# A change to a kernel

A Trainium2 kernel in Tile for eight cores. Each change is traced through the code before it is run; then its result is given, and at the end why.

## The inputs

From the reference program:

~~~python
kernel_name = 'mk_xattn_ffn_d2_seqx_r8_ca89b7'
~~~

The reference program's inputs, by name, type and shape, before any split over the cores:

~~~text
x: bfloat16 [64, 128, 128]
fside_BxSxS_0: bfloat16 [64, 128, 128]
ctx_1024: bfloat16 [64, 120, 128]
L0_xattn_Wq: bfloat16 [128, 128]
L0_xattn_bq: bfloat16 [128]
L0_xattn_Wk: bfloat16 [128, 128]
L0_xattn_bk: bfloat16 [128]
L0_xattn_Wv: bfloat16 [128, 128]
L0_xattn_bv: bfloat16 [128]
L0_xattn_Wp: bfloat16 [128, 128]
L0_xattn_bp: bfloat16 [128]
L0_ffn_wqkv: bfloat16 [24, 128]
L0_ffn_w1: bfloat16 [8, 704, 128]
L0_ffn_w2: bfloat16 [8, 128, 352]
L1_xattn_W_q: bfloat16 [128, 128]
L1_xattn_b_q: bfloat16 [128]
L1_xattn_W_k: bfloat16 [128, 128]
L1_xattn_b_k: bfloat16 [128]
L1_xattn_W_v: bfloat16 [128, 128]
L1_xattn_b_v: bfloat16 [128]
L1_xattn_W_o: bfloat16 [128, 128]
L1_xattn_b_o: bfloat16 [128]
L1_ffn_Wg: bfloat16 [8, 128]
L1_ffn_bg: bfloat16 [8]
L1_ffn_W1: bfloat16 [8, 64, 128]
L1_ffn_W2: bfloat16 [8, 128, 64]
~~~

## The kernel

This version passes the check below.

~~~python
from concourse import mybir
F32 = mybir.dt.float32
BF = mybir.dt.bfloat16
F16 = mybir.dt.float16
FR = mybir.dt.float32r
ACT = mybir.ActivationFunctionType
ALU = mybir.AluOpType
AX = mybir.AxisListType
EP = mybir.EngineType
NB = 8
S = 128
D = 128
SM = 120
H = 16
E0 = 8
F0 = 352
CAP = 64
SPIN = 368
EPS = 1e-5
SC = 8 ** -0.5
SHIFT = 6.0
FCH = [(0, 128), (128, 128), (224, 128)]
def input_shard_spec():
    b = (("core_a", "core_b", "hbm"), None, None)
    return {"x": b, "fside_BxSxS_0": b, "ctx_1024": b}
def kernel(tc, ins, outs):
    nc = tc.nc
    V, A, G, T, SY = nc.vector, nc.scalar, nc.gpsimd, nc.tensor, nc.sync
    out = outs[0]
    with (
        tc.sbuf_pool(name="cst", bufs=1) as cp,
        tc.sbuf_pool(name="wk", bufs=2) as wp,
        tc.psum_pool(name="pS", bufs=2) as pS,
        tc.psum_pool(name="pO", bufs=2) as pO,
        tc.psum_pool(name="pM", bufs=2) as pM,
    ):
        xin = [cp.tile([S, 4, D], BF, name="xin%d" % h) for h in range(2)]
        cxi = cp.tile([SM, NB, D], BF, name="cxi")
        wq = cp.tile([D, D], BF, name="wq")
        wk = cp.tile([D, D], BF, name="wk")
        wv = cp.tile([D, D], BF, name="wv")
        wpj = cp.tile([D, D], BF, name="wpj")
        brows = cp.tile([128, D], BF, name="brows")
        wrt = cp.tile([32, D], BF, name="wrt")
        fsT = cp.tile([D, NB, S], BF, name="fsT")
        cxT = cp.tile([D, NB, SM], BF, name="cxT")
        w1T = cp.tile([D, E0, 2 * F0], BF, name="w1T")
        w2T = cp.tile([128, 3, E0, D], BF, name="w2T")
        be = cp.tile([2, D], BF, name="be")
        warm1 = cp.tile([128, 1], F32, name="warm1")
        l1T = cp.tile([D, 4, D], BF, name="l1T")
        u1T = cp.tile([D, 4, 128], BF, name="u1T")
        u2T = cp.tile([128, 4, D], BF, name="u2T")
        junk = cp.tile([128, 512], BF, name="junk")
        V.memset(junk[:], 0.0)
        V.memset(brows[:], 0.0)
        V.memset(warm1[:], 0.0)
        A.activation(warm1[:], warm1[:], ACT.Exp)
        def row(eng, i, n, w=D, dst=brows):
            eng.dma_start(out=dst[i:i + 1, 0:w], in_=ins[n][:].rearrange("(o d) -> o d", o=1))
        def tload(dst, src):
            SY.dma_start_transpose(out=dst, in_=src)
        SY.dma_start(out=xin[0][:, 0, :], in_=ins["x"][0, :, :])
        SY.dma_start(out=xin[0][:, 1:4, :], in_=ins["x"][1:4, :, :].rearrange("b p d -> p b d"))
        A.dma_start(out=wk[:], in_=ins["L0_xattn_Wk"][:, :])
        A.dma_start(out=wq[:], in_=ins["L0_xattn_Wq"][:, :])
        row(A, 0, "L0_xattn_bq", dst=be)
        row(A, 1, "L0_xattn_bk", dst=be)
        tload(fsT[:].rearrange("d b q -> d (b q)"), ins["fside_BxSxS_0"][:, :, :].rearrange("b p d -> (b p) d"))
        A.dma_start(out=wv[:], in_=ins["L0_xattn_Wv"][:, :])
        tload(cxT[:].rearrange("d b q -> d (b q)"), ins["ctx_1024"][:, :, :].rearrange("b p d -> (b p) d"))
        SY.dma_start(out=cxi[:], in_=ins["ctx_1024"][:, :, :].rearrange("b p d -> p b d"))
        row(SY, 2, "L0_xattn_bv")
        SY.dma_start(out=wpj[:], in_=ins["L0_xattn_Wp"][:, :])
        row(SY, 3, "L0_xattn_bp")
        SY.dma_start(out=xin[1][:], in_=ins["x"][4:8, :, :].rearrange("b p d -> p b d"))
        SY.dma_start(out=wrt[0:24, :], in_=ins["L0_ffn_wqkv"][:, :])
        SY.dma_start(out=wrt[24:32, :], in_=ins["L1_ffn_Wg"][:, :])
        for i, n in ((4, "L1_xattn_b_q"), (5, "L1_xattn_b_k"), (6, "L1_xattn_b_v"), (7, "L1_xattn_b_o")):
            row(SY, i, n)
        row(SY, 8, "L1_ffn_bg", 8)
        for i, n in enumerate(["W_k", "W_v", "W_q", "W_o"]):
            tload(l1T[:, (1, 2, 0, 3)[i], :], ins["L1_xattn_" + n][:, :])
        tload(w1T[:].rearrange("d e f -> d (e f)"), ins["L0_ffn_w1"][:, :, :].rearrange("e f d -> (e f) d"))
        for c, (f0, fn) in enumerate(FCH):
            tload(w2T[:fn, c, :, :].rearrange("f e h -> f (e h)"), ins["L0_ffn_w2"][:, :, f0:f0 + fn].rearrange("e h f -> (e h) f"))
        tload(u1T[:].rearrange("d c r -> d (c r)"), ins["L1_ffn_W1"][:, :, :].rearrange("e r d -> (e r) d"))
        u2i = cp.tile([D, E0, 64], BF, name="u2i")
        SY.dma_start(out=u2i[:], in_=ins["L1_ffn_W2"][:, :, :].rearrange("e d r -> d e r"))
        ident = cp.tile([128, 128], BF, name="ident")
        identf = cp.tile([128, 128], F32, name="identf")
        mhalf = cp.tile([128, 4], F32, name="mhalf")
        G.memset(identf[:], 1.0)
        G.affine_select(out=identf[:], in_=identf[:], pattern=[[-1, 128]], compare_op=ALU.is_equal, fill=0.0, base=0, channel_multiplier=1)
        V.memset(mhalf[:], -0.5)
        hmg = cp.tile([128, 4, 4], F32, name="hmg")
        G.memset(hmg[:], 1.0)
        G.affine_select(out=hmg[:], in_=hmg[:], pattern=[[-8, 4], [-32, 4]], compare_op=ALU.is_ge, fill=0.0, base=0, channel_multiplier=1)
        G.affine_select(out=hmg[:], in_=hmg[:], pattern=[[8, 4], [32, 4]], compare_op=ALU.is_ge, fill=0.0, base=7, channel_multiplier=-1)
        V.tensor_copy(ident[:], identf[:])
        hm = cp.tile([128, 4], F32, name="hm")
        V.tensor_reduce(hm[:], hmg[:], axis=AX.X, op=ALU.add)
        vf = cp.tile([S, NB, H, 9], F16, name="vf")
        vc = cp.tile([SM, NB, H, 9], F16, name="vc")
        v1 = cp.tile([SM, NB, H, 9], BF, name="v1")
        wq32 = cp.tile([D, D], F32, name="wq32")
        wp32 = cp.tile([D, D], F32, name="wp32")
        V.tensor_copy(wq32[:], wq[:])
        warm = pS.tile([128, 2, 512], F32, name="S")
        def spin(n):
            for k in range(n):
                T.matmul(warm[:, k % 2, :], lhsT=junk[:, 0:128], rhs=junk[:], start=True, stop=True)
        def tpose(dst, srcs, evac=None, rows=128, cols=128, dt=BF):
            n = len(srcs)
            pt = pM.tile([128, n, 128], dt, name="M")
            idn = ident if dt == BF else identf
            for i, s in enumerate(srcs):
                p = s.shape[0]
                T.transpose(pt[:s.shape[1], i, :p], s, idn[:p, :p])
            (evac or V.tensor_copy)(dst, pt[:rows, :, :cols])
        def ln_norm(src, xn, i0, i1, pool=0):
            n = i1 - i0
            st = wp.tile([128, n, 6], F32, name="st%d" % n)
            mv = wp.tile([128, n, 2], F32, name="mv%d" % n)
            for i in range(n):
                V.bn_stats(st[:, i, :], src[:, i0 + i, :])
            for i in range(n):
                V.bn_aggr(mv[:, i, :], st[:, i, :])
            rs = wp.tile([128, n], F32, name="rs%d" % n)
            nm = wp.tile([128, n], F32, name="nm%d" % n)
            e = G if pool else V
            e.tensor_scalar(rs[:], mv[:, :, 1], EPS, None, op0=ALU.add)
            G.tensor_tensor(rs[:], rs[:], mhalf[:, :n], op=ALU.pow)
            if pool:
                G.tensor_tensor(nm[:], mv[:, :, 0], rs[:], op=ALU.mult)
                G.tensor_scalar(nm[:], nm[:], -1.0, None, op0=ALU.mult)
            else:
                V.scalar_tensor_tensor(nm[:], in0=mv[:, :, 0], scalar=-1.0, in1=rs[:], op0=ALU.mult, op1=ALU.mult)
            for i in range(n):
                e.tensor_scalar(xn[:, i0 + i, :], src[:, i0 + i, :], rs[:, i:i + 1], nm[:, i:i + 1], op0=ALU.mult, op1=ALU.add)
        def make_q(xnT, w, bi, dt, nm, i, pool=False):
            qp = pM.tile([128, 1, S], F32, name="M")
            T.matmul(qp[:, 0, :], lhsT=w, rhs=xnT[:, i, :], start=True, stop=True)
            qb = wp.tile([128, 4, S], dt, name="qb" + nm, tag="qb", bufs=5)
            mb = hm[:].rearrange("p (j o) -> p j o", o=1).to_broadcast([128, 4, S])
            if pool:
                qs = wp.tile([128, 1, S], F32, name="qs")
                if nm == "1":
                    A.activation(qs[:], qp[:], ACT.Identity, bias=bcol[:, bi:bi + 1])
                else:
                    V.tensor_scalar(qs[:], qp[:], bcol[:, bi:bi + 1], None, op0=ALU.add)
                G.tensor_tensor(qb[:], qs[:].to_broadcast([128, 4, S]), mb, op=ALU.mult)
            else:
                V.scalar_tensor_tensor(qb[:], in0=qp[:].to_broadcast([128, 4, S]), scalar=bcol[:, bi:bi + 1], in1=mb, op0=ALU.add, op1=ALU.mult)
            return qb
        def bias_mm(o, i, n, stop=False, start=False, rep=1):
            r = brows[:, :n] if rep == 1 else brows[:, :n].rearrange("p (o n) -> p o n", o=1).to_broadcast([128, rep, n])
            T.matmul(o, lhsT=ident[:, i:i + 1].to_broadcast([128, o.shape[0]]), rhs=r, start=start, stop=stop, skip_group_check=True)
        def v_proj(dst, xT, n, w, bi, hf):
            vp = pM.tile([128, 4, D], F32, name="M")
            bias_mm(vp[:n], bi, D, start=True, rep=4)
            for i in range(4):
                T.matmul(vp[:n, i, :], lhsT=xT[:, 4 * hf + i, :], rhs=w, start=False, stop=True, skip_group_check=True)
            V.tensor_copy(dst[:, 4 * hf:4 * hf + 4, :, 0:8], vp[:n].rearrange("p b (h e) -> p b h e", e=8))
        xr = [cp.tile([S, 4, D], F32, name="xr%d" % h) for h in range(2)]
        xo = [cp.tile([S, 2, D], BF, name="xo%d" % q) for q in range(4)]
        gd = cp.tile([128, 320], BF, name="gd")
        ones = cp.tile([128, 1], BF, name="ones")
        V.memset(ones[:], 1.0)
        flag = cp.tile([1, 1], mybir.dt.int32, name="flag")
        rds = [cp.tile([128, NB, H], F32, name="rd%d" % l) for l in range(2)]
        qbs, pts, ops, ob = {}, {}, {}, [None]
        def score(l, b, k):
            kT, kn, va = KT[l][k // 2]
            if k % 2 == 0:
                pts[l, b, k // 2] = wp.tile([128, H, S], BF if l else F16, name="P%d%d" % (k // 2, l), tag="P%d" % (k // 2))
            P, qb, gg = pts[l, b, k // 2], qbs[l, b], k % 2
            sp = pS.tile([128, 2, 512], F32, name="S")
            for g2 in range(2):
                g = 2 * gg + g2
                T.matmul(sp[:kn, g2, :], lhsT=kT[32 * g:32 * g + 32, b, :], rhs=qb[32 * g:32 * g + 32, :, :].rearrange("p j q -> p (j q)"), start=True, stop=True)
            A.activation(P[:kn, 8 * gg:8 * gg + 8, :].rearrange("p h q -> p (h q)"), sp[:kn, :, :].rearrange("p g n -> p (g n)"), ACT.Exp, scale=SC, bias=0.0 if l else -SHIFT)
        def score_max(l, b):
            kts, qb = KT[l], qbs[l, b]
            for ti in range(len(kts)):
                pts[l, b, ti] = wp.tile([128, H, S], BF if l else F16, name="P%d%d" % (ti, l), tag="P%d" % ti)
            for g in range(4):
                sp = pS.tile([128, 2, 512], F32, name="S")
                s4 = sp[:].rearrange("p t (j k) -> p t j k", j=4)
                mx = wp.tile([128, 2, 4], F32, name="mx")
                for ti, (kT, kn, va) in enumerate(kts):
                    for j in range(4):
                        T.matmul(s4[:, ti, j, :kn], lhsT=qb[32 * g:32 * g + 32, j, :], rhs=kT[32 * g:32 * g + 32, b, :], start=True, stop=True)
                    V.tensor_reduce(mx[:, ti, :], s4[:, ti, :, :kn], axis=AX.X, op=ALU.max)
                if len(kts) == 2:
                    V.tensor_tensor(mx[:, 0, :], mx[:, 0, :], mx[:, 1, :], op=ALU.max)
                u = wp.tile([128, 2, 4, 128], F32, name="u", bufs=1)
                for ti, (kT, kn, va) in enumerate(kts):
                    V.tensor_tensor(u[:, ti, :, :kn], s4[:, ti, :, :kn], mx[:, 0, :].rearrange("p (j o) -> p j o", o=1).to_broadcast([128, 4, kn]), op=ALU.subtract)
                    A.activation(u[:, ti, :, :kn], u[:, ti, :, :kn], ACT.Exp, scale=SC)
                    tpose(pts[l, b, ti][:kn, 4 * g:4 * g + 4, :], [u[:, ti, j, :kn] for j in range(4)], rows=kn, dt=F32)
        def check(l, b0, b1, eng):
            lo, hi = (1e-30, 1e30) if l else (1.0 / 60000.0, 32.0)
            r = rds[l][:, b0:b1, :].rearrange("p b h -> p (b h)")
            n = 16 * (b1 - b0)
            ge, le = wp.tile([128, n], BF, name="ge%d" % n), wp.tile([128, n], BF, name="le%d" % n)
            eng.tensor_scalar(ge[:], r, lo, None, op0=ALU.is_ge)
            eng.tensor_scalar(le[:], r, hi, None, op0=ALU.is_le)
            eng.tensor_tensor(gd[:, 128 * l + 16 * b0:128 * l + 16 * b1], ge[:], le[:], op=ALU.mult)
        def pv(l, b, ti, h0, h1):
            if ti == 0 and h0 == 0 and l:
                ob[0] = pO.tile([128, 512], F32, name="O")
            if ti == 0 and h0 == 0:
                ops[l, b] = ob[0][:, 0:9 * H].rearrange("p (h e) -> p h e", e=9)
            kT, kn, va = KT[l][ti]
            for h in range(h0, h1):
                T.matmul(ops[l, b][:, h, :], lhsT=pts[l, b, ti][:kn, h, :], rhs=va[:kn, b, h, :], start=ti == 0 and h == 0, stop=ti == len(KT[l]) - 1, skip_group_check=True)
        def norm(l, b):
            op, rd = ops[l, b], rds[l][:, b, :]
            V.reciprocal(rd, op[:, :, 8])
            on = wp.tile([128, H, 8], BF if l else F32, name="on%d" % l)
            V.tensor_tensor(on[:], op[:, :, 0:8], rd.rearrange("p (h o) -> p h o", o=1).to_broadcast([128, H, 8]), op=ALU.mult)
            ops[l, b] = on
        def turn(l, b):
            dt = BF if l else F32
            oT = wp.tile([128, 1, 128], dt, name="oT%d" % l)
            tpose(oT[:], [ops[l, b][:].rearrange("p h e -> p (h e)")], dt=dt)
            ops[l, b] = oT
        def proj(l, b):
            hf, i = b // 4, b % 4
            res = xr[hf] if l else xin[hf]
            yp = pM.tile([128, D], F32, name="M")
            bias_mm(yp[:], 7 if l else 3, D, start=True)
            T.matmul(yp[:], lhsT=ops[l, b][:, 0, :], rhs=l1T[:, 3, :] if l else wp32[:], start=False, stop=True, skip_group_check=True)
            V.tensor_tensor(xr[hf][:, i, :], yp[:], res[:, i, :], op=ALU.add)
        def ln_pair(q, dt, pool=0):
            xn = wp.tile([128, 2, D], dt, name="xn" if dt == BF else "xnf")
            ln_norm(xr[q // 2][:, 2 * (q % 2):2 * (q % 2) + 2, :], xn, 0, 2, pool)
            return xn
        def turn_pair(xn, dt):
            xnT = wp.tile([D, 2, S], dt, name="xnT" if dt == BF else "xnTf")
            tpose(xnT[:], [xn[:, i, :] for i in range(2)], dt=dt)
            return xnT
        def top2(lg):
            m8 = wp.tile([128, 2, 8], F32, name="m8")
            for i in range(2):
                V.max(m8[:, i, :], lg[:, i, :])
            t = wp.tile([128, 2, 2], F32, name="gt2")
            V.tensor_tensor(t[:, :, 0], m8[:, :, 0], m8[:, :, 1], op=ALU.subtract)
            A.activation(t[:, :, 0], t[:, :, 0], ACT.Tanh, scale=0.5)
            V.tensor_scalar(t[:, :, 1], t[:, :, 0], -0.5, 0.5, op0=ALU.mult, op1=ALU.add)
            mk = wp.tile([128, 2, 8], BF, name="mk")
            V.tensor_tensor(mk[:], lg[:], m8[:, :, 1:2].to_broadcast([128, 2, 8]), op=ALU.is_ge)
            g = wp.tile([128, 2, 8], F32, name="g")
            V.tensor_tensor(g[:], lg[:], m8[:, :, 0:1].to_broadcast([128, 2, 8]), op=ALU.is_ge)
            V.tensor_tensor(g[:], g[:], t[:, :, 0:1].to_broadcast([128, 2, 8]), op=ALU.mult)
            V.tensor_tensor(g[:], g[:], t[:, :, 1:2].to_broadcast([128, 2, 8]), op=ALU.add)
            gb = wp.tile([128, 2, 8], BF, name="gb")
            V.tensor_tensor(gb[:], g[:], mk[:], op=ALU.mult)
            return mk, gb
        def router(xnT, tanh_exp):
            rp = pM.tile([128, 2, 24], F32, name="M")
            for i in range(2):
                T.matmul(rp[:, i, :], lhsT=xnT[:, i, :], rhs=wrT32[:], start=True, stop=True)
            r = wp.tile([128, 2, 24], F32, name="r")
            V.tensor_copy(r[:], rp[:])
            p = wp.tile([128, 2, 8, 8], F32, name="rp")
            V.tensor_tensor(p[:], r[:, :, 0:8].rearrange("p b (e o) -> p b e o", o=1).to_broadcast([128, 2, 8, 8]),
                            r[:, :, 8:16].rearrange("p b (o j) -> p b o j", o=1).to_broadcast([128, 2, 8, 8]), op=ALU.mult)
            m = wp.tile([128, 2, 8], F32, name="rm")
            V.tensor_reduce(m[:], p[:], axis=AX.X, op=ALU.max)
            V.tensor_tensor(p[:], p[:], m[:].rearrange("p b (e o) -> p b e o", o=1).to_broadcast([128, 2, 8, 8]), op=ALU.subtract)
            pf = p[:].rearrange("p b e j -> p (b e j)")
            if tanh_exp:
                A.activation(pf, pf, ACT.Tanh, scale=0.5)
                u = wp.tile([128, 128], F32, name="rq")
                V.tensor_scalar(u[:], pf, -1.0, 1.0, op0=ALU.mult, op1=ALU.add)
                V.reciprocal(u[:], u[:])
                V.scalar_tensor_tensor(pf, in0=pf, scalar=1.0, in1=u[:], op0=ALU.add, op1=ALU.mult)
            else:
                A.activation(pf, pf, ACT.Exp)
            z = wp.tile([128, 2, 8], F32, name="rs2")
            V.tensor_reduce(z[:], p[:], axis=AX.X, op=ALU.add)
            V.tensor_tensor(p[:], p[:], r[:, :, 16:24].rearrange("p b (o j) -> p b o j", o=1).to_broadcast([128, 2, 8, 8]), op=ALU.mult)
            n = wp.tile([128, 2, 8], F32, name="rn")
            V.tensor_reduce(n[:], p[:], axis=AX.X, op=ALU.add)
            V.reciprocal(z[:], z[:])
            V.tensor_tensor(n[:], n[:], z[:], op=ALU.mult)
            return top2(n)
        xgs, ogTs, hss = {}, {}, {}
        def dispatch(q, tanh_exp, pool, actcopy, late=0):
            hf, o, c = q // 2 + 2 * late, 2 * (q % 2), {}
            if q % 2 == 0:
                xgs[hf] = wp.tile([D, E0, 4, CAP], BF, name="xg")
                ogTs[hf] = wp.tile([128, 4, 4, 128], BF, name="ogT")
            def d0():
                c["xn"] = ln_pair(q, F32, pool)
                c["xb"] = wp.tile([128, 2, D], BF, name="xb")
                G.tensor_copy(c["xb"][:], c["xn"][:])
            def d1():
                c["xnT"] = turn_pair(c["xn"], F32)
            def d2():
                c["mk"], c["gb"] = router(c["xnT"], tanh_exp)
            def d3():
                mk = c["mk"][:].rearrange("p b e -> p (b e)")
                rp = pM.tile([128, 16], F32, name="M")
                T.matmul(rp[:], lhsT=tri[:], rhs=mk, start=True, stop=True)
                rk = wp.tile([128, 16], BF, name="rk")
                V.scalar_tensor_tensor(rk[:], in0=mk, scalar=-192.0, in1=rp[:], op0=ALU.mult, op1=ALU.add)
                if late:
                    V.tensor_scalar(rk[:], rk[:], -float(CAP), None, op0=ALU.add)
                else:
                    V.tensor_scalar(gd[:, 256 + 16 * q:272 + 16 * q], rp[:], CAP - 0.5, None, op0=ALU.is_lt)
                oh = c["oh"] = wp.tile([128, CAP, 16], BF, name="oh")
                V.tensor_tensor(oh[:], iot[:], rk[:].rearrange("p (o b) -> p o b", o=1).to_broadcast([128, CAP, 16]), op=ALU.is_equal)
                og = c["og"] = wp.tile([128, CAP, 16], BF, name="og")
                V.tensor_tensor(og[:], oh[:], c["gb"][:].rearrange("p b e -> p (b e)").rearrange("p (o b) -> p o b", o=1).to_broadcast([128, CAP, 16]), op=ALU.mult)
            def d4(i):
                gp = pM.tile([128, E0, CAP], F32, name="M")
                T.matmul(gp[:], lhsT=c["xb"][:, i, :], rhs=c["oh"][:, :, 8 * i:8 * i + 8].rearrange("p s e -> p e s"), start=True, stop=True)
                (A.copy if actcopy else V.tensor_copy)(xgs[hf][:, :, o + i, :], gp[:])
            def d5():
                pt = pM.tile([128, 2, 4, 128], BF, name="M")
                for i in range(2):
                    for pr in range(4):
                        for e2 in range(2):
                            T.transpose(pt[64 * e2:64 * e2 + 64, i, pr, :], c["og"][:, :, 8 * i + 2 * pr + e2], ident[:])
                (A.copy if actcopy else V.tensor_copy)(ogTs[hf][:, o:o + 2], pt[:])
            return [d0, d1, d2, d3, lambda: d4(0), lambda: d4(1), d5]
        hh, hps = {}, {}
        def ex_up(hf, st):
            pr, ci = divmod(st, 3)
            f0, fn = FCH[ci]
            xg = xgs[hf]
            sp = pS.tile([128, 2, 2, 256], F32, name="S")
            for ag in range(2):
                for e2 in range(2):
                    T.matmul(sp[:, ag, e2, :], lhsT=w1T[:, 2 * pr + e2, F0 * ag + f0:F0 * ag + f0 + fn], rhs=xg[:, 2 * pr + e2, :, :].rearrange("d b s -> d (b s)"), start=True, stop=True)
            sl = wp.tile([128, 512], BF, name="sl", bufs=3)
            A.activation(sl[:], sp[:, 0, :, :].rearrange("p e n -> p (e n)"), ACT.Silu)
            h = hh[hf, st] = wp.tile([128, 2, 4, CAP], BF, name="h", bufs=4)
            hv, gv = h[:].rearrange("p e b s -> p (e b s)"), sp[:, 1, :, :].rearrange("p e n -> p (e n)")
            if ci == 1:
                gs = wp.tile([128, 512], BF, name="gs")
                A.copy(gs[:], gv)
                V.tensor_tensor(hv, gs[:], sl[:], op=ALU.mult)
            else:
                V.tensor_tensor(hv, gv, sl[:], op=ALU.mult)
        def ex_down(hf, st):
            pr, ci = divmod(st, 3)
            if st == 0:
                hss[hf] = wp.tile([128, 4, 4, D], BF, name="hs")
            if ci == 0:
                hps[hf] = pO.tile([128, 4, D], F32, name="O")
            hp, h = hps[hf], hh[hf, st]
            for b in range(4):
                for e2 in range(2):
                    T.matmul(hp[64 * e2:64 * e2 + 64, b, :], lhsT=h[:, e2, b, :], rhs=w2T[:, ci, 2 * pr + e2, :], start=(ci == 0 and b == 0), stop=ci == 2, skip_group_check=True)
            if ci == 2:
                A.copy(hss[hf][:, pr], hp[:])
        def ex_join(hf, bs=(0, 1, 2, 3)):
            n = len(bs)
            yp = pM.tile([128, n, D], F32, name="M")
            for b in bs:
                for pr in range(4):
                    T.matmul(yp[:, b - bs[0], :], lhsT=ogTs[hf][:, b, pr, :], rhs=hss[hf][:, pr, b, :], start=pr == 0, stop=pr == 3)
            xv = xr[hf % 2][:, bs[0]:bs[0] + n, :]
            V.tensor_tensor(xv, yp[:], xv, op=ALU.add)
        def ffn1(q):
            hf, o, c = q // 2, 2 * (q % 2), {}
            def f0():
                c["xn"] = ln_pair(q, BF)
                c["xrr"] = wp.tile([128, 2, D], FR, name="xrr")
                A.copy(c["xrr"][:], xr[hf][:, o:o + 2, :])
            def f1():
                c["xnT"] = turn_pair(c["xn"], BF)
            def f2():
                rp = pM.tile([128, 2, 8], F32, name="M")
                for i in range(2):
                    T.matmul(rp[:, i, :], lhsT=c["xnT"][:, i, :], rhs=wrT[:, 0, 24:32], start=True, stop=False, skip_group_check=True)
                    bias_mm(rp[:, i, :], 8, 8, stop=True)
                lg = wp.tile([128, 2, 8], F32, name="lg")
                V.tensor_copy(lg[:], rp[:])
                _, c["gt"] = top2(lg)
            def f3(c2):
                sp = c["sp", c2] = pS.tile([128, 2, 2, 256], F32, name="S")
                for k in range(2):
                    T.matmul(sp[:, 0, k, :], lhsT=u1T[:, 2 * c2 + k, :], rhs=c["xnT"][:].rearrange("d b q -> d (b q)"), start=True, stop=True)
                sl = c["sl", c2] = wp.tile([128, 512], BF, name="sl", bufs=3)
                A.activation(sl[:], sp[:, 0, :, :].rearrange("p k n -> p (k n)"), ACT.Gelu)
            def f4(c2):
                sp = c["sp", c2]
                for k in range(2):
                    for i in range(2):
                        for e2 in range(2):
                            e = 2 * (2 * c2 + k) + e2
                            T.matmul(sp[64 * e2:64 * e2 + 64, 1, k, 128 * i:128 * i + 128], lhsT=c["gt"][:, i, e:e + 1].to_broadcast([128, 64]), rhs=ident[:], start=True, stop=True)
                h = c["h", c2] = wp.tile([128, 2, 256], BF, name="h1", tag="h", bufs=4)
                V.tensor_tensor(h[:].rearrange("p k n -> p (k n)"), sp[:, 1, :, :].rearrange("p k n -> p (k n)"), c["sl", c2][:], op=ALU.mult)
            def f5(c2):
                if c2 == 0:
                    c["acc"] = pO.tile([128, 2, D], F32, name="O")
                    for t in range(2):
                        for i in range(2):
                            T.matmul(c["acc"][:, t, :], lhsT=sel[:, i, t, :], rhs=c["xrr"][:, i, :], start=t == 0 and i == 0, stop=False, skip_group_check=True)
                for k in range(2):
                    for t in range(2):
                        T.matmul(c["acc"][:, t, :], lhsT=c["h", c2][:, k, :].rearrange("p (n t) -> p t n", t=2)[:, t, :], rhs=u2T[:, 2 * c2 + k, :], start=False, stop=(c2 == 1 and k == 1), skip_group_check=True)
            def f6():
                A.copy(xo[q][:], c["acc"][:])
            return dict(f0=f0, f1=f1, f2=f2, f3=f3, f4=f4, f5=f5, f6=f6)
        bcol = cp.tile([128, 32], F32, name="bcol")
        kfT = cp.tile([D, NB, S], FR, name="kfT")
        cxR = cp.tile([D, NB, SM], FR, name="cxR")
        def k_proj(hf):
            kp = pM.tile([128, 512], F32, name="M")
            T.matmul(kp[:], lhsT=wk[:], rhs=fsT[:, 4 * hf:4 * hf + 4, :].rearrange("d b q -> d (b q)"), start=True, stop=True)
            A.activation(kfT[:, 4 * hf:4 * hf + 4, :].rearrange("d b q -> d (b q)"), kp[:], ACT.Identity, bias=bcol[:, 1:2])
        xnA = wp.tile([128, 4, D], F32, name="xnf")
        xnTA = wp.tile([D, 4, S], F32, name="xnTf")
        with tc.manual_schedule(engines={EP.PE, EP.Pool}):
            spin(17)
            ln_norm(xin[0], xnA, 0, 1)
            ln_norm(xin[0], xnA, 1, 4)
            tpose(xnTA[:, 0:1, :], [xnA[:, 0, :]], dt=F32)
            pt = pM.tile([128, 2], BF, name="M")
            T.transpose(pt[:, :], be[:], ident[:2, :2])
            V.tensor_copy(bcol[:, 0:2], pt[:, 0:2])
            spin(3)
            qbs[0, 0] = make_q(xnTA, wq32[:], 0, FR, "0", 0)
            spin(2)
            k_proj(0)
            spin(3)
        A.copy(cxR[:, 0:4], cxT[:, 0:4])
        for t, n in ((vf, S), (vc, SM), (v1, SM)):
            V.memset(t[:n, :, :, 8:9], 1.0)
        for h in range(2):
            G.tensor_copy(vc[:, 4 * h:4 * h + 4, :, 0:8], cxi[:, 4 * h:4 * h + 4, :].rearrange("p b (h e) -> p b h e", e=8))
            if h == 0:
                G.tensor_copy(wp32[:], wpj[:])
        G.tensor_copy(cxR[:, 4:8], cxT[:, 4:8])
        tri = cp.tile([128, 128], BF, name="tri")
        G.memset(tri[:], 1.0)
        G.affine_select(out=tri[:], in_=tri[:], pattern=[[1, 128]], compare_op=ALU.is_gt, fill=0.0, base=0, channel_multiplier=-1)
        self_ = cp.tile([128, 2, 2, 128], F32, name="self_")
        sel = cp.tile([128, 2, 2, 128], FR, name="sel")
        iot_i = cp.tile([128, CAP], mybir.dt.int32, name="iot_i")
        G.iota(iot_i[:], pattern=[[1, CAP]], base=-192, channel_multiplier=0)
        iot = cp.tile([128, CAP, 16], BF, name="iot")
        G.tensor_copy(iot[:], iot_i[:].rearrange("p (s o) -> p s o", o=1).to_broadcast([128, CAP, 16]))
        wrT = cp.tile([D, 1, 32], BF, name="wrT")
        wrT32 = cp.tile([D, 24], F32, name="wrT32")
        k1T = cp.tile([D, NB, SM], BF, name="k1T")
        def k1_proj(hf):
            kp = pM.tile([128, 4 * SM], F32, name="M")
            T.matmul(kp[:], lhsT=l1T[:, 1, :], rhs=cxT[:, 4 * hf:4 * hf + 4, :].rearrange("d b q -> d (b q)"), start=True, stop=True)
            V.tensor_scalar(k1T[:, 4 * hf:4 * hf + 4, :].rearrange("d b q -> d (b q)"), kp[:], bcol[:, 5:6], None, op0=ALU.add)
        def small():
            pt = pM.tile([128, 128], BF, name="M")
            T.transpose(pt[:, :], brows[:], ident[:])
            V.tensor_copy(bcol[:, 2:16], pt[:, 2:16])
            tpose(wrT[:], [wrt[:]], cols=32)
            V.tensor_copy(wrT32[:], wrT[:, 0, 0:24])
        def u2_turn():
            tpose(u2T[:], [u2i[:, 2 * c:2 * c + 2, :].rearrange("d e r -> d (e r)") for c in range(4)], evac=lambda o, i: V.tensor_scalar(o, i, 2.0, None, op0=ALU.mult))
        KT = [[(cxR, SM, vc), (kfT, S, vf)], [(k1T, SM, v1)]]
        xnB = wp.tile([128, 4, D], F32, name="xnf4", tag="xnf4")
        xnTB = wp.tile([D, 4, S], F32, name="xnTf4", tag="xnTf4")
        todo = {}
        def at(t, *fs):
            todo.setdefault(t, []).extend(fs)
        def set_q(l, b, xT, w, bi, dt, nm, i, pool):
            def f():
                qbs[l, b] = make_q(xT, w, bi, dt, nm, i, pool)
            return f
        def run(t):
            for f in todo.pop(t, ()):
                f()
        at(0, lambda: tpose(xnTA[:, 1:4, :], [xnA[:, i, :] for i in range(1, 4)], dt=F32))
        for b in range(1, 4):
            at((1, 3, 5)[b - 1], set_q(0, b, xnTA, wq32[:], 0, FR, "0", b, b > 1))
        at(2, lambda: v_proj(vf, fsT, S, wv[:], 2, 0))
        at(5, lambda: k_proj(1))
        at(8, lambda: ln_norm(xin[1], xnB, 0, 4, 4))
        at(10, lambda: tpose(xnTB[:], [xnB[:, i, :] for i in range(4)], dt=F32))
        at(9, lambda: v_proj(vf, fsT, S, wv[:], 2, 1))
        at(12, small)
        for i in range(4):
            at(13 + 3 * i, set_q(0, 4 + i, xnTB, wq32[:], 0, FR, "0", i, True))
        at(14, lambda: k1_proj(0))
        at(15, lambda: v_proj(v1, cxT, SM, l1T[:, 2, :], 6, 0))
        at(17, lambda: k1_proj(1))
        at(18, lambda: v_proj(v1, cxT, SM, l1T[:, 2, :], 6, 1))
        at(20, u2_turn)
        at(21, lambda: G.memset(w2T[0:32, 2, :, :], 0.0))
        def make_sel():
            G.memset(self_[:], 1.0)
            G.affine_select(out=self_[:], in_=self_[:], pattern=[[128, 2], [-1, 2], [-2, 128]], compare_op=ALU.is_equal, fill=0.0, base=0, channel_multiplier=1)
            G.tensor_copy(sel[:], self_[:])
        at(46, make_sel)
        for b in range(8):
            t = 4 * b
            at(t + 3, lambda b=b: pv(0, b, 0, 0, 16))
            at(t + 4, lambda b=b: pv(0, b, 1, 0, 8))
            at(t + 5, lambda b=b: (pv(0, b, 1, 8, 16), norm(0, b)))
            at(t + 7, lambda b=b: turn(0, b))
            at(t + 8, lambda b=b: proj(0, b))
        ds = [dispatch(q, q >= 2, q < 2, q >= 1) for q in range(4)]
        for q, sl in ((0, (12, 15, 16, 22, 24, 25, 26)), (1, (20, 23, 24, 29, 31, 31, 33)), (2, (28, 31, 32, 37, 39, 39, 40)), (3, (36, 39, 40, 45, 47, 47, 48))):
            for k, t in enumerate(sl):
                at(t, ds[q][k])
        with tc.manual_schedule(engines={EP.PE}):
            for t in range(32):
                score(0, t // 4, t % 4)
                if t % 4 == 2:
                    ob[0] = pO.tile([128, 512], F32, name="O")
                if t > 1:
                    T.matmul(ob[0][:, 512 - SPIN:], lhsT=junk[:, 0:128], rhs=junk[:, 0:SPIN], start=t % 4 == 2, stop=True, skip_group_check=True)
                run(t)
            for t in range(12):
                ex_up(0, t)
                run(32 + t)
                if t > 1:
                    ex_down(0, t - 2)
            ex_down(0, 10)
            run(44)
            ex_down(0, 11)
            def l1_q(q):
                c = {}
                def a():
                    c["xn"] = ln_pair(q, BF)
                def d():
                    c["xnT"] = turn_pair(c["xn"], BF)
                def e(i):
                    qbs[1, 2 * q + i] = make_q(c["xnT"], l1T[:, 0, :], 4, BF, "1", i, q < 2)
                return [a, d, lambda: e(0), lambda: e(1)]
            la, lb, lc, ld = [l1_q(q) for q in range(4)]
            run(45)
            ex_join(0, (0, 1))
            run(46)
            ex_join(0, (2, 3))
            run(47)
            for t, f in ((0, la[0]), (1, lb[0]), (4, la[1]), (6, la[2]), (7, la[3]), (8, lb[1]), (9, lb[2]), (10, lb[3])):
                at(t + 48, f)
            for t in range(12):
                ex_up(1, t)
                run(48 + t)
                if t > 1:
                    ex_down(1, t - 2)
            ex_down(1, 10)
            ex_down(1, 11)
            score(1, 0, 0)
            ex_join(1, (0, 1))
            score(1, 0, 1)
            ex_join(1, (2, 3))
            F = [ffn1(q) for q in range(4)]
            for b in range(8):
                t = 2 * b
                at(t + 103, lambda b=b: (pv(1, b, 0, 0, 16), norm(1, b)))
                at(t + 105, lambda b=b: turn(1, b))
                at(t + 106, lambda b=b: proj(1, b))
            for t, f in ((2, lc[0]), (3, ld[0]), (4, lc[1]), (5, lc[2]), (6, lc[3]), (6, ld[1]), (7, ld[2]), (8, ld[3])):
                at(t + 100, f)
            for q, sl in ((0, (9, 12, 13)), (1, (13, 16, 17)), (2, (17, 20, 21))):
                at(100 + sl[0], F[q]["f0"])
                at(100 + sl[1], F[q]["f1"])
                at(100 + sl[2], F[q]["f2"])
            at(111, lambda: check(0, 0, 8, G))
            at(115, lambda: check(1, 0, 6, G))
            for t in range(2, 16):
                score(1, t // 2, t % 2)
                run(100 + t)
            every = [cp.tile([128, 8, 2 * D], BF, name="every%d" % q) for q in range(4)]
            ov = out[:, :, :].rearrange("(r q b) p d -> q r (b p d)", r=8, q=4)
            def send(q):
                with tc.collective(replica_groups=[list(range(8))], shared_outs=[every[q][:]], sems=1) as cc:
                    (recv,) = cc.sems
                    inc = cc.remote_dma_broadcast_einops(every[q][:], xo[q][:].rearrange("p b d -> p (b d)"), remote_sem=recv, repeat="R p f -> S p R f")
                    cc.wait_inc(recv, inc, acquire=[every[q][:]])
                for r in range(0, 8, 4):
                    SY.dma_start(out=ov[q, r:r + 4].rearrange("r (p x) -> p r x", p=128), in_=every[q][:, r:r + 4, :])
            def fin(f):
                return [lambda: f["f3"](0), lambda: f["f3"](1), lambda: f["f4"](0), lambda: f["f4"](1), lambda: f["f5"](0), lambda: (f["f5"](1), f["f6"]())]
            a0, a1, a2, a3 = [fin(F[q]) for q in range(4)]
            run(116)
            a0[0](), a0[1]()
            run(117)
            a0[2](), a0[3]()
            run(118)
            a1[0](), a0[4](), a1[1](), a0[5]()
            check(1, 6, 8, V)
            fp = pM.tile([1, 320], F32, name="M")
            T.matmul(fp[:], lhsT=ones[:], rhs=gd[:], start=True, stop=True)
            fm = wp.tile([1, 1], F32, name="fm")
            V.tensor_reduce(fm[:], fp[:], axis=AX.X, op=ALU.min)
            V.tensor_scalar(flag[:], fm[:], 127.5, None, op0=ALU.is_lt)
            run(119), run(120)
            a1[2](), a1[3](), a1[4]()
            run(121)
            a1[5](), a2[0](), a2[1]()
            run(122)
            a2[2](), a2[3](), a2[4](), a2[5]()
            assert not todo
            def redo():
                for hf in range(2):
                    xn = wp.tile([128, 4, D], F32, name="xnf4", tag="xnf4")
                    xnT = wp.tile([D, 4, S], F32, name="xnTf4", tag="xnTf4")
                    ln_norm(xin[hf], xn, 0, 4)
                    tpose(xnT[:], [xn[:, i, :] for i in range(4)], dt=F32)
                    for i in range(4):
                        b = 4 * hf + i
                        qbs[0, b] = make_q(xnT, wq32[:], 0, FR, "0", i)
                        score_max(0, b)
                        ob[0] = pO.tile([128, 512], F32, name="O")
                        pv(0, b, 0, 0, 16)
                        pv(0, b, 1, 0, 16)
                        norm(0, b)
                        turn(0, b)
                        proj(0, b)
                    for late in range(2):
                        for q in range(2 * hf, 2 * hf + 2):
                            for f in dispatch(q, False, 0, False, late):
                                f()
                    for k in (hf, hf + 2):
                        for t in range(12):
                            ex_up(k, t)
                            ex_down(k, t)
                        ex_join(k, (0, 1))
                        ex_join(k, (2, 3))
                    for q in range(2 * hf, 2 * hf + 2):
                        for f in l1_q(q):
                            f()
                        for b in (2 * q, 2 * q + 1):
                            score_max(1, b)
                            pv(1, b, 0, 0, 16)
                            norm(1, b)
                            turn(1, b)
                            proj(1, b)
                        if q < 3:
                            f = ffn1(q)
                            f["f0"](), f["f1"](), f["f2"]()
                            for g in fin(f):
                                g()
            bad = nc.values_load(flag[0:1, 0:1], min_val=0, max_val=1, skip_runtime_bounds_check_because="the result of a comparison is 0 or 1")
            with tc.If(bad > 0):
                redo()
            F[3]["f0"]()
            send(0)
            send(1)
            send(2)
            F[3]["f1"]()
            a3[0](), a3[1]()
            F[3]["f2"]()
            a3[2](), a3[3](), a3[4](), a3[5]()
            send(3)
~~~

## The check

Each version is built for the chip and then run in the instruction-level simulator with its race detector on. The run must end, and the outputs must be finite and agree with the reference within bounds. A version can fail by a data race, a semaphore race, a deadlock, NaN or inf, wrong values, a read of memory that it has not written, or a refusal by the build. The simulator fills memory that was never written with NaN and refuses most reads of bytes that still belong to an earlier tile. Tile gives a tile its slot at its first write; tiles of one tag take their slots in the order in which the code first writes them, while other ready work may be reordered; a deadlock over slots is found when the kernel is built.

## Change 1, to the kernel above

~~~diff
--- before.py
+++ after.py
@@ -233,15 +233,17 @@
             bias_mm(yp[:], 7 if l else 3, D, start=True)
             T.matmul(yp[:], lhsT=ops[l, b][:, 0, :], rhs=l1T[:, 3, :] if l else wp32[:], start=False, stop=True, skip_group_check=True)
             V.tensor_tensor(xr[hf][:, i, :], yp[:], res[:, i, :], op=ALU.add)
-        def ln_pair(q, dt, pool=0):
-            xn = wp.tile([128, 2, D], dt, name="xn" if dt == BF else "xnf")
+        def ln_pair(q, dt, pool=0, xn=None):
+            if xn is None:
+                xn = wp.tile([128, 2, D], dt, name="xn" if dt == BF else "xnf")
             ln_norm(xr[q // 2][:, 2 * (q % 2):2 * (q % 2) + 2, :], xn, 0, 2, pool)
             return xn
-        def turn_pair(xn, dt):
-            xnT = wp.tile([D, 2, S], dt, name="xnT" if dt == BF else "xnTf")
+        def turn_pair(xn, dt, xnT=None):
+            if xnT is None:
+                xnT = wp.tile([D, 2, S], dt, name="xnT" if dt == BF else "xnTf")
             tpose(xnT[:], [xn[:, i, :] for i in range(2)], dt=dt)
             return xnT
-        def top2(lg):
+        def top2(lg, gb=None):
             m8 = wp.tile([128, 2, 8], F32, name="m8")
             for i in range(2):
                 V.max(m8[:, i, :], lg[:, i, :])
@@ -255,7 +257,8 @@
             V.tensor_tensor(g[:], lg[:], m8[:, :, 0:1].to_broadcast([128, 2, 8]), op=ALU.is_ge)
             V.tensor_tensor(g[:], g[:], t[:, :, 0:1].to_broadcast([128, 2, 8]), op=ALU.mult)
             V.tensor_tensor(g[:], g[:], t[:, :, 1:2].to_broadcast([128, 2, 8]), op=ALU.add)
-            gb = wp.tile([128, 2, 8], BF, name="gb")
+            if gb is None:
+                gb = wp.tile([128, 2, 8], BF, name="gb")
             V.tensor_tensor(gb[:], g[:], mk[:], op=ALU.mult)
             return mk, gb
         def router(xnT, tanh_exp):
@@ -366,14 +369,16 @@
                     T.matmul(yp[:, b - bs[0], :], lhsT=ogTs[hf][:, b, pr, :], rhs=hss[hf][:, pr, b, :], start=pr == 0, stop=pr == 3)
             xv = xr[hf % 2][:, bs[0]:bs[0] + n, :]
             V.tensor_tensor(xv, yp[:], xv, op=ALU.add)
+        keep = [(cp.tile([128, 2, D], BF, name="kxn%d" % q), cp.tile([D, 2, S], BF, name="kxT%d" % q), cp.tile([128, 2, 8], BF, name="kgt%d" % q), cp.tile([128, 2, D], FR, name="kxr%d" % q)) for q in (2, 3)]
         def ffn1(q):
             hf, o, c = q // 2, 2 * (q % 2), {}
+            kxn, kxT, kgt, kxr = keep[q - 2] if q >= 2 else (None,) * 4
             def f0():
-                c["xn"] = ln_pair(q, BF)
-                c["xrr"] = wp.tile([128, 2, D], FR, name="xrr")
-                A.copy(c["xrr"][:], xr[hf][:, o:o + 2, :])
+                c["xn"] = ln_pair(q, BF, xn=kxn)
+                c["xrr"] = kxr or wp.tile([128, 2, D], FR, name="xrr")
+                G.tensor_copy(c["xrr"][:], xr[hf][:, o:o + 2, :])
             def f1():
-                c["xnT"] = turn_pair(c["xn"], BF)
+                c["xnT"] = turn_pair(c["xn"], BF, kxT)
             def f2():
                 rp = pM.tile([128, 2, 8], F32, name="M")
                 for i in range(2):
@@ -381,7 +386,7 @@
                     bias_mm(rp[:, i, :], 8, 8, stop=True)
                 lg = wp.tile([128, 2, 8], F32, name="lg")
                 V.tensor_copy(lg[:], rp[:])
-                _, c["gt"] = top2(lg)
+                _, c["gt"] = top2(lg, kgt)
             def f3(c2):
                 sp = c["sp", c2] = pS.tile([128, 2, 2, 256], F32, name="S")
                 for k in range(2):
@@ -561,7 +566,7 @@
                 at(t + 106, lambda b=b: proj(1, b))
             for t, f in ((2, lc[0]), (3, ld[0]), (4, lc[1]), (5, lc[2]), (6, lc[3]), (6, ld[1]), (7, ld[2]), (8, ld[3])):
                 at(t + 100, f)
-            for q, sl in ((0, (9, 12, 13)), (1, (13, 16, 17)), (2, (17, 20, 21))):
+            for q, sl in ((0, (9, 12, 13)), (1, (13, 16, 17)), (2, (17, 19, 21))):
                 at(100 + sl[0], F[q]["f0"])
                 at(100 + sl[1], F[q]["f1"])
                 at(100 + sl[2], F[q]["f2"])
@@ -572,34 +577,35 @@
                 run(100 + t)
             every = [cp.tile([128, 8, 2 * D], BF, name="every%d" % q) for q in range(4)]
             ov = out[:, :, :].rearrange("(r q b) p d -> q r (b p d)", r=8, q=4)
-            def send(q):
-                with tc.collective(replica_groups=[list(range(8))], shared_outs=[every[q][:]], sems=1) as cc:
-                    (recv,) = cc.sems
-                    inc = cc.remote_dma_broadcast_einops(every[q][:], xo[q][:].rearrange("p b d -> p (b d)"), remote_sem=recv, repeat="R p f -> S p R f")
-                    cc.wait_inc(recv, inc, acquire=[every[q][:]])
-                for r in range(0, 8, 4):
-                    SY.dma_start(out=ov[q, r:r + 4].rearrange("r (p x) -> p r x", p=128), in_=every[q][:, r:r + 4, :])
+            def send(qs):
+                with tc.collective(replica_groups=[list(range(8))], shared_outs=[every[q][:] for q in qs], sems=len(qs)) as cc:
+                    inc = {}
+                    for q, recv in zip(qs, cc.sems):
+                        inc[q] = cc.remote_dma_broadcast_einops(every[q][:], xo[q][:].rearrange("p b d -> p (b d)"), remote_sem=recv, repeat="R p f -> S p R f")
+                    for q, recv in zip(qs, cc.sems):
+                        cc.wait_inc(recv, inc[q], acquire=[every[q][:]])
+                for q in qs:
+                    for r in range(0, 8, 4):
+                        SY.dma_start(out=ov[q, r:r + 4].rearrange("r (p x) -> p r x", p=128), in_=every[q][:, r:r + 4, :])
             def fin(f):
                 return [lambda: f["f3"](0), lambda: f["f3"](1), lambda: f["f4"](0), lambda: f["f4"](1), lambda: f["f5"](0), lambda: (f["f5"](1), f["f6"]())]
             a0, a1, a2, a3 = [fin(F[q]) for q in range(4)]
             run(116)
             a0[0](), a0[1]()
             run(117)
-            a0[2](), a0[3]()
-            run(118)
-            a1[0](), a0[4](), a1[1](), a0[5]()
             check(1, 6, 8, V)
             fp = pM.tile([1, 320], F32, name="M")
             T.matmul(fp[:], lhsT=ones[:], rhs=gd[:], start=True, stop=True)
             fm = wp.tile([1, 1], F32, name="fm")
             V.tensor_reduce(fm[:], fp[:], axis=AX.X, op=ALU.min)
             V.tensor_scalar(flag[:], fm[:], 127.5, None, op0=ALU.is_lt)
-            run(119), run(120)
-            a1[2](), a1[3](), a1[4]()
+            a0[2](), a0[3]()
+            run(118), run(119)
+            a1[0](), a0[4](), a1[1](), a0[5]()
+            run(120)
+            F[3]["f0"]()
             run(121)
-            a1[5](), a2[0](), a2[1]()
-            run(122)
-            a2[2](), a2[3](), a2[4](), a2[5]()
+            a1[2](), a1[3](), a1[4](), a1[5]()
             assert not todo
             def redo():
                 for hf in range(2):
@@ -636,20 +642,21 @@
                             norm(1, b)
                             turn(1, b)
                             proj(1, b)
+                        f = F[q] if q >= 2 else ffn1(q)
+                        f["f0"]()
                         if q < 3:
-                            f = ffn1(q)
-                            f["f0"](), f["f1"](), f["f2"]()
+                            f["f1"](), f["f2"]()
+                        if q < 2:
                             for g in fin(f):
                                 g()
             bad = nc.values_load(flag[0:1, 0:1], min_val=0, max_val=1, skip_runtime_bounds_check_because="the result of a comparison is 0 or 1")
             with tc.If(bad > 0):
                 redo()
-            F[3]["f0"]()
-            send(0)
-            send(1)
-            send(2)
+            A.activation(warm1[:], warm1[:], ACT.Gelu)
+            send((0, 1))
             F[3]["f1"]()
-            a3[0](), a3[1]()
+            a2[0](), a2[1]()
             F[3]["f2"]()
+            a2[2](), a3[0](), a2[3](), a3[1](), a2[4](), a2[5]()
             a3[2](), a3[3](), a3[4](), a3[5]()
-            send(3)
+            send((2, 3))
~~~

### Trace

1. Hunks in order.
 - `ln_pair`, `turn_pair`, `top2`: optional destination; without one, the old `wp` tiles.
 - `keep`: eight `cp` tiles for q = 2, 3: `kxn`, `kxT`, `kgt`, `kxr`.
 - `ffn1`: uses them for q >= 2; the `xrr` copy moves from `A.copy` to `G.tensor_copy`.
 - `f2`: passes `kgt`.
 - F2's `f1` slot moves from 120 to 119.
 - `send(qs)`: two broadcasts in one collective, `sems=len(qs)`.
 - Order of 116 to 122: guard matmul moves up, a1 moves down, `F[3]["f0"]` moves before the `If`, a2 moves after it.
 - `redo`: `f0` for every q, `f1`/`f2` for q < 3, `fin` for q < 2.
 - Tail: a Gelu on `warm1`, `send((0, 1))`, a2 and a3 interleaved, `send((2, 3))`.

2. Space of `keep`. Per partition: 512 + 512 + about 32 + 1024, so about 2.1 KB per q and 4.1 KB for both. Does that fit? The `cst` tiles come to about 82,300 bytes before (largest: `every` 16,384, `w1T` 11,264, `w2T` 6,144), so about 86,400 after. The `wk` tags come to about 105,000 (`P0`+`P1` 16,384, `qb` 10,240, `xg`, `ogT`, `hs` 8,192 each, `oh`, `og`, `xnf`, `xnTf`, `xnf4`, `xnTf4` 4,096 each, and the rest). The total is near 191,000 of roughly 213,000 usable, about 20 KB clear. The names `kxn2`, `kxn3` and so on are distinct, so the eight do not share a slot.

3. Is the Pool copy legal? `G.tensor_copy(c["xrr"][:], xr[hf][:, o:o + 2, :])` has SBUF on both sides, F32 to FR. PSUM is not touched, which is the limit the Trainium skill's GPSIMD page states for this engine. `make_sel` runs the same conversion into `sel`, and fp32r is what the f5 matmul's `sel` and `xrr` both need. The reader waits through Tile's dependencies on the tile. In `kxr or wp.tile(...)`, q >= 2 takes an object and q < 2 gets `None`; the printed lines show no length or truth method on a tile that would make this misbehave.

4. Are data ready under the new 116 to 121 order? proj(1,b) is at 106 + 2b: b = 4 at 114, 5 at 116, 6 at 118, 7 at 120. F2's `f0` at 117 needs b = 4, 5: ready. F2's `f1` at 119 reads `kxn2` from 117; `f2` at 121 reads `kxT2` from 119. `F[3]["f0"]()` comes after `run(120)`, whose proj(1,7) completes `xr[1][:, 2:4]`. F1's `f1` at 116 and `f2` at 117 precede `a1[0]`.

5. Is the guard whole when read? pv/norm of b = 7 is at 117, and `check(1, 6, 8, V)` follows `run(117)`, so `rds[1][:, 6:8]` is written. Columns of `gd`: 0..128 by check(0,0,8) at 111, 128..224 by check(1,0,6) at 115 (norm 5 at 113), 224..256 here, 256..320 by the four d3. All 320 are covered before the `fp` matmul. `assert not todo`: the last keys 118, 119, 120, 121 are all run; nothing sits at 122.

6. Can the fixed PE order run out of slots on the way? `pS` has two. a0's f3(0), f3(1) take both after 116; `run(117)` uses only `pO` and `pM`; `fp` uses `pM`. f4(0), f4(1) then fill `sp[:, 1]` and V's products read them, freeing both slots. a1[0] takes the first, a1[1] the second. `pO`: pv 6 and pv 7 hold two; acc of a0 needs norm 6, whose matmuls are earlier. acc of a1 needs norm 7, also earlier. `fp` in `pM` waits for V's and G's checks, which depend only on earlier PE work. `sl` has three: a1[1] needs the first `sl`, read by a0's f4(0), already issued. The order has no back edge.

7. The tail. a2[0], a2[1] take both `pS` slots; `F[3]["f2"]` uses `pM`. a2[2] finishes sp0 and then a3[0] takes its slot; a2[3] finishes sp1, which must come before a3[1], and does. `sl`: the fourth is a3[1]'s, needing a2's first, read in a2[2]. `h` has four: two for a2, two for a3. `pO`: two accs. No tile is asked for before its predecessor's reader in PE order.

8. Do wrong contents survive the `If`? Values crossing it are `kxn2/3`, `kxT2`, `kgt2` and `kxr2/3`. They are in `cp`, so the `wp` rotations within `redo` (`xn`, `xnT`, `gb`, `xrr`) cannot reuse their bytes. Inside, `f = F[q] if q >= 2 else ffn1(q)` rebinds the dictionary entries to the same tiles, so one address holds either version. In `redo` with hf = 1, q = 2: l1 proj of b = 4, 5, then f0, f1, f2; q = 3: proj of 6, 7, then f0 only. After the `If`, F3's f1 and f2 and all of a2, a3 run on them. For q < 2, `fin(f)` rewrites `xo[0]` and `xo[1]` before `send((0, 1))`. Nothing is left stale on either path.

9. In the collective, can one wait be met by the other broadcast? `zip(qs, cc.sems)` gives each q its own `recv`, and each `wait_inc` uses `inc[q]` of that same broadcast. Two broadcasts in flight sharing one semaphore, with a wait for the count of one, would be the hazard described on the Trainium skill's DMA page; here there is one per q. `acquire=[every[q][:]]` precedes the stores of that q. `xo[0]`, `xo[1]` are written by a0[5], a1[5]; `xo[2]`, `xo[3]` by a2[5], a3[5] before the last send. How the context opens two broadcasts is not printed.

10. The Gelu on `warm1` reads 1.0, left by the Exp of a zeroed tile, and has no reader. It alters no result.

11. No fault was found on either branch. The riskiest new access is the read after the `If` of tiles written before it and again inside it; it is closed by `f = F[q] if q >= 2 else ffn1(q)` together with `cp`'s fixed slots. Next is the paired broadcast, closed by one semaphore per q. The forecast is that the version passes, with residual doubt about the unprinted collective context.

Verdict before the run: it passes the check (chance of passing: 80 in 100).

### Result

The version passed the check.

## Why change 1 passed

A near version deadlocked:

~~~text
concourse.bass_interp.DeadlockException: Deadlock detected!
Tile S_6682 (needed by I-6683, InstMatmult from kernel.py::393) is waiting for a slot of tag 'S' (without tag= or offset=, a tile's tag is its name) of pool 'pS' (bufs=2); all of that tag's slots are held by S_6651, S_6656.
If the tiles on a line above must be live at the same time, raise bufs= for their tag or give some of them another tag.
Core 0, ins I-6684, InstMatmult from kernel.py::393 deadlocked waiting for instruction I-6683, InstMatmult from kernel.py::393 to start in instruction I-6684
[cut]
~~~

From that version to this one:

~~~diff
--- before.py
+++ after.py
@@ -658,6 +658,5 @@
             a2[0](), a2[1]()
             F[3]["f2"]()
-            a3[0](), a2[2](), a2[3](), a2[4]()
-            a3[1](), a2[5]()
+            a2[2](), a3[0](), a2[3](), a3[1](), a2[4](), a2[5]()
             a3[2](), a3[3](), a3[4](), a3[5]()
             send((2, 3))
~~~

The place where this version could most easily have broken is the tail's use of pool `pS`, where tag `S` has `bufs=2`. `a2[0](), a2[1]()` run F2's `f3(0)` and `f3(1)`. Each allocates an S tile that its `f4` still has to fill in `sp[:, 1]` and Vector has to read in the product that writes `h`. No slot is free before one such product.

The line `a2[2](), a3[0](), a2[3](), a3[1](), a2[4](), a2[5]()` puts each `f4` of a2 ahead of the `f3` of a3 that needs a slot.

The near version wrote `a3[0](), a2[2](), ...`. Its message says `S_6682`, needed by I-6683, waits while `S_6651` and `S_6656` hold all slots. By the line numbers of the diff, line 393 is the matmul of `f3`. One `f3` takes five numbers (S_6651 to S_6656), and the 21 left before `S_6682` are the tiles and instructions of `F[3]["f2"]`. So those two are the tiles of `a2[0]` and `a2[1]`, and I-6683 is the first matmul of `a3[0]`. The code stands under `tc.manual_schedule(engines={EP.PE})`, so TensorE keeps the written order. The `f4` matmuls that would free a slot stand behind I-6683, and the wait never ends.

The deciding rule, two slots per tag, comes from `pS`'s declaration and the message. That fault stops the build, so no program reaches a chip. The simulator pass settles nothing about the chip.

The trace in hindsight. Step 7 decided it: both `pS` slots go to a2, and "sp0" is finished in `a2[2]` before `a3[0]` takes its slot. No step's conclusion is false, but the list in step 8 is loose: `kxn2` is not read after the `If` (outside `redo` its reader is F2's `f1` at 119), and `xo[0]` and `xo[1]`, which that step names only later, do cross it. The recounts hold: 2,080 bytes per q and 4,160 for both in `keep`, 320 columns of `gd`, proj of b = 7 at 120. Step 9 rested on the unprinted collective context; the pass settles that doubt for the simulator, as it does the object test `kxr or wp.tile(...)` of step 3. The trace ranked the tiles crossing the `If` as the riskiest access; those are closed as step 8 says, but the near version broke at step 7's point, which step 11 did not name. Whether the `redo` arm ran is not shown.

To carry over. When a change interleaves two chains on a TensorE order fixed by `manual_schedule`, list each tag's allocations against its `bufs` and check that the last reader of the tile to be replaced depends on no matmul written after the new tile's first write.
